# Layer-0 gather phase: moving the batch statistics of the last two hidden blocks into the following trip, with new starting counts for the semaphores around them

A Trainium2 kernel in raw Bass, reviewed for correctness before it was run.

## The reference

~~~python
import numpy as np
import jax
import jax.numpy as jnp
def _softmax(x, axis=-1):
    return jax.nn.softmax(x, axis=axis)
def _gelu(x):
    return jax.nn.gelu(x, approximate=True)
def _silu(x):
    return jax.nn.silu(x)
def _sigmoid(x):
    return jax.nn.sigmoid(x)
def _layernorm(x, axis=-1, eps=1e-05):
    m = jnp.mean(x, axis=axis, keepdims=True)
    v = jnp.var(x, axis=axis, keepdims=True)
    return (x - m) / jnp.sqrt(v + eps)
def _scatter_add(tgt, idx, src, axis=0):
    return tgt.at[idx].add(src)
def _segment_sum(src, seg, n):
    return jax.ops.segment_sum(src, seg, n)
kernel_name = 'mk_gnn_resnorm_d2_gnn_r8_901800'
def setup_inputs(seed: int=0):
    np.random.seed(seed)
    _w = jnp.asarray
    def _rec_inputs():
        import jax
        import jax.numpy as jnp
        _gk = jax.random.key(seed)
        x = -0.0002117 + 1 * jax.random.normal(jax.random.fold_in(_gk, 1), (6250, 512), jnp.float32)
        src = jax.random.randint(jax.random.fold_in(_gk, 2), (100000,), 0, 6250, jnp.int32)
        dst = jax.random.randint(jax.random.fold_in(_gk, 3), (100000,), 0, 6250, jnp.int32)
        _o = jnp.argsort(dst, stable=True)
        src = src[_o]
        dst = dst[_o]
        return (x, src, dst)
    x, src, dst = _rec_inputs()
    def _L0_gnn_setup():
        import jax, jax.numpy as jnp
        import numpy as np
        BN_EPS = 1e-05
        def batch_norm(h, gamma, beta):
            mu = jnp.mean(h, axis=0)
            var = jnp.var(h, axis=0)
            return (h - mu) * jax.lax.rsqrt(var + BN_EPS) * gamma + beta
        key = jax.random.key(seed)
        ks = jax.random.split(key, 6)
        N, E, dim = (6250, 200000, 512)
        hidden = dim * 2
        x = jax.random.normal(ks[0], (N, dim), dtype=jnp.float32)
        edge_index = jax.random.randint(ks[1], (2, E), 0, N, dtype=jnp.int64)
        s1 = 1.0 / np.sqrt(dim)
        s2 = 1.0 / np.sqrt(hidden)
        return {'x': x, 'edge_index': edge_index, 'eps': jnp.float32(0.0), 'W1': jax.random.uniform(ks[2], (dim, hidden), jnp.float32, -s1, s1), 'b1': jnp.zeros((hidden,), jnp.float32), 'g1': jnp.ones((hidden,), jnp.float32), 'be1': jnp.zeros((hidden,), jnp.float32), 'W2': jax.random.uniform(ks[3], (hidden, dim), jnp.float32, -s2, s2), 'b2': jnp.zeros((dim,), jnp.float32), 'g2': jnp.ones((dim,), jnp.float32), 'be2': jnp.zeros((dim,), jnp.float32)}
    _L0_gnn_all = _L0_gnn_setup()
    _L0_gnn_in = {k: v for k, v in _L0_gnn_all.items() if k in ('eps', 'W1', 'b1', 'g1', 'be1', 'W2', 'b2', 'g2', 'be2')}
    del _L0_gnn_all
    def _L1_gnn_setup():
        import jax, jax.numpy as jnp
        import numpy as np
        N_NODES = 2500
        N_EDGES = 18750
        D_IN = 512
        D_OUT = 512
        BN_EPS = 1e-05
        key = jax.random.key(seed)
        k1, k2, k3, k4 = jax.random.split(key, 4)
        x = jax.random.normal(k1, (N_NODES, D_IN), dtype=jnp.float32)
        src = jax.random.randint(k2, (N_EDGES,), 0, N_NODES, dtype=jnp.int64)
        dst = jax.random.randint(k3, (N_EDGES,), 0, N_NODES, dtype=jnp.int64)
        W = jax.random.normal(k4, (D_OUT, D_IN), dtype=jnp.float32) * (1.0 / np.sqrt(D_IN))
        b = jnp.zeros((D_OUT,), dtype=jnp.float32)
        gamma = jnp.ones((D_OUT,), dtype=jnp.float32)
        beta = jnp.zeros((D_OUT,), dtype=jnp.float32)
        return {'x': x, 'src': src, 'dst': dst, 'W': W, 'b': b, 'gamma': gamma, 'beta': beta}
    _L1_gnn_all = _L1_gnn_setup()
    _L1_gnn_in = {k: v for k, v in _L1_gnn_all.items() if k in ('W', 'b', 'gamma', 'beta')}
    del _L1_gnn_all
    return {'x': x, 'src': src, 'dst': dst, 'L0_gnn_eps': _L0_gnn_in['eps'], 'L0_gnn_W1': _L0_gnn_in['W1'], 'L0_gnn_b1': _L0_gnn_in['b1'], 'L0_gnn_g1': _L0_gnn_in['g1'], 'L0_gnn_be1': _L0_gnn_in['be1'], 'L0_gnn_W2': _L0_gnn_in['W2'], 'L0_gnn_b2': _L0_gnn_in['b2'], 'L0_gnn_g2': _L0_gnn_in['g2'], 'L0_gnn_be2': _L0_gnn_in['be2'], 'L1_gnn_W': _L1_gnn_in['W'], 'L1_gnn_b': _L1_gnn_in['b'], 'L1_gnn_gamma': _L1_gnn_in['gamma'], 'L1_gnn_beta': _L1_gnn_in['beta']}
def reference(x, src, dst, L0_gnn_eps, L0_gnn_W1, L0_gnn_b1, L0_gnn_g1, L0_gnn_be1, L0_gnn_W2, L0_gnn_b2, L0_gnn_g2, L0_gnn_be2, L1_gnn_W, L1_gnn_b, L1_gnn_gamma, L1_gnn_beta):
    import jax
    import jax.numpy as jnp
    def _L0_gnn_ref(x, edge_index, eps, W1, b1, g1, be1, W2, b2, g2, be2):
        import jax, jax.numpy as jnp
        import numpy as np
        BN_EPS = 1e-05
        def batch_norm(h, gamma, beta):
            mu = jnp.mean(h, axis=0)
            var = jnp.var(h, axis=0)
            return (h - mu) * jax.lax.rsqrt(var + BN_EPS) * gamma + beta
        N = x.shape[0]
        src, dst = (edge_index[0], edge_index[1])
        agg = jax.ops.segment_sum(x[src], dst, num_segments=N)
        h = (1.0 + eps) * x + agg
        h = jax.nn.relu(batch_norm(h @ W1 + b1, g1, be1))
        h = h @ W2 + b2
        h = jax.nn.relu(batch_norm(h, g2, be2))
        return x + h
    def _L1_gnn_ref(x, src, dst, W, b, gamma, beta):
        import jax, jax.numpy as jnp
        import numpy as np
        N_NODES = 2500
        N_EDGES = 18750
        D_IN = 512
        D_OUT = 512
        BN_EPS = 1e-05
        n = x.shape[0]
        agg = jax.ops.segment_sum(x[src], dst, num_segments=n)
        indeg = jax.ops.segment_sum(jnp.ones(dst.shape, dtype=x.dtype), dst, num_segments=n)
        h = jnp.where(indeg[:, None] > 0, agg, x)
        h = jnp.einsum('nd,od->no', h, W) + b
        h = jax.nn.relu(h)
        mean = jnp.mean(h, axis=0)
        var = jnp.var(h, axis=0)
        h = (h - mean) * jax.lax.rsqrt(var + BN_EPS) * gamma + beta
        return h
    edge_index = jnp.stack([src, dst])
    x = _layernorm(x + _L0_gnn_ref(x, edge_index, L0_gnn_eps, L0_gnn_W1, L0_gnn_b1, L0_gnn_g1, L0_gnn_be1, L0_gnn_W2, L0_gnn_b2, L0_gnn_g2, L0_gnn_be2), axis=-1)
    x = _layernorm(x + _L1_gnn_ref(x, src, dst, L1_gnn_W, L1_gnn_b, L1_gnn_gamma, L1_gnn_beta), axis=-1)
    return x
_drawn_inputs = setup_inputs
def setup_inputs(seed=0):
    import zlib
    import numpy as np
    out = dict(_drawn_inputs(seed))
    spreads = {'L0_gnn_b1': (0.0, 0.8),
     'L0_gnn_g1': (1.0, 0.2),
     'L0_gnn_be1': (0.0, 0.1),
     'L0_gnn_b2': (0.0, 0.8),
     'L0_gnn_g2': (1.0, 0.2),
     'L0_gnn_be2': (0.0, 0.1),
     'L1_gnn_b': (0.0, 0.686),
     'L1_gnn_gamma': (1.0, 0.2),
     'L1_gnn_beta': (0.0, 0.1)}
    factors = {}
    for name, (base, spread) in spreads.items():
        noise = np.random.default_rng([zlib.crc32(name.encode()), seed]).standard_normal(out[name].shape)
        drawn = base * np.exp(spread * noise) if base else spread * noise
        out[name] = jnp.asarray(drawn.astype(out[name].dtype))
    for name, factor in factors.items():
        out[name] = (out[name] * factor).astype(out[name].dtype)
    return out
~~~

## The kernel before

This version passed the check below.

Parts that the change does not touch are left out, as marked.

~~~python
import concourse.bass as bass
from concourse import mybir
from contextlib import ExitStack
F32 = mybir.dt.float32
F32R = mybir.dt.float32r
BF16 = mybir.dt.bfloat16
I16 = mybir.dt.int16
I32 = mybir.dt.int32
ALU = mybir.AluOpType
ACT = mybir.ActivationFunctionType
AX = mybir.AxisListType
BN_EPS = 1e-05
LN_EPS = 1e-05
P = 128
class Shapes:
    def __init__(self, n, d, e, h):
        self.N, self.D, self.E, self.H = n, d, e, h
        self.NT = max(k for k in range(1, P + 1) if n % (2 * k) == 0 and (n // (2 * k)) % 2 == 1)
        self.TILES = n // self.NT
        self.PAIRS = self.TILES // 2
        self.W = 2 * self.NT
        self.STEP_TILES = max(k for k in range(1, 6) if self.TILES % k == 0)
# ... lines 23 to 57 left out
class PhaseSemaphores:
# ... lines 59 to 61 left out
    def __call__(self, name):
        self.sems.append(self.nc.alloc_semaphore(f"{self.label}_{name}"))
# ... lines 64 to 67 left out
class Setup:
    def __init__(self, nc, z, m, sem, at, room):
        self.nc, self.z, self.m = nc, z, m
        T, R = z.TILES, z.ROW_BLOCKS
# ... lines 72 to 138 left out
    def sync(self, sp):
        z, m = self.z, self.m
        R = z.ROW_BLOCKS
# ... lines 142 to 175 left out
    def gpsimd(self, pool):
        nc, z, m = self.nc, self.z, self.m
        T, R = z.TILES, z.ROW_BLOCKS
# ... lines 179 to 195 left out
        pool.wait_ge(self.first_known, 1)
        nc.gpsimd.sem_inc(self.waited, 1)
    def tensor(self, pe):
        nc, z, m = self.nc, self.z, self.m
        T, R = z.TILES, z.ROW_BLOCKS
# ... lines 201 to 236 left out
    def vector(self, dve):
        nc, z, m = self.nc, self.z, self.m
        T, R = z.TILES, z.ROW_BLOCKS
# ... lines 240 to 321 left out
        link(nc.vector.tensor_scalar(m.self_weight[:], self.eps_in[:], 1.0, None, ALU.add))
        nc.vector.sem_inc(self.control_ready, 1)
def gather_phase(nc, z, m, layer):
    KM = z.KH if layer == 0 else z.KD
    OWN_PARTS = 16 * len(sprayed(z.NT))
    SPLIT = z.SPLIT[layer]
    WINDOW = z.WINDOW
    SPLIT_AT, ORDER = z.split_places(layer), z.order(layer)
    WHOLE_AT = [p for p in range(WINDOW) if p not in SPLIT_AT]
    HALVES = KM // 2
    USES = z.PAIRS * z.ALL_GROUPS
    S = z.SLOTS[layer]
    BLOCKS, PART = z.CHUNKS // S, z.CHUNKS % S
    ENDS = -(-S // z.BLOCK)
    EARLY_SLOTS = S // 2 // z.BLOCK * z.BLOCK
    assert S <= P and ORDER[-1] in WHOLE_AT
    PER_TILE = WINDOW // 2
    USED_START = PER_TILE + 1
    w_hi, w_lo = (m.w1_hi, m.w1_lo) if layer == 0 else (m.w3_hi, m.w3_lo)
    W_PARTS = z.KD * z.H // z.D if layer == 0 else 1
    table = m.x_d if layer == 0 else m.x1_d
    stats, bn_tmp = (m.stats1, m.bn_tmp1) if layer == 0 else (m.stats3, m.bn_tmp3)
    TURN_AT = 7 if layer == 0 else 8
    PIECE = 6 if layer == 0 else 3
    PIECES = KM * 3 * z.KD // PIECE
    PIECE_AT = {14 + n * 22 // 15 if layer == 0 else 16 + n: n for n in range(PIECES)}
    assert len(PIECE_AT) == PIECES and max(PIECE_AT) <= 2 * WINDOW
    EARLY = 4 if layer == 0 else 2
    assert EARLY <= SPLIT
    with ExitStack() as ctx:
        sb = lambda name, shape, dt=F32: ctx.enter_context(nc.sbuf_tensor(f"{name}_{layer}", shape, dt))
        sem = PhaseSemaphores(nc, ctx, f"gather{layer}")
        two = lambda name: [sem(f"{name}{h}") for h in range(2)]
        if layer == 0:
            ctx.enter_context(nc.sbuf_tensor("more_slots", [P, S - z.W2_SLOTS, z.D], F32))
            m.need[0] = sb("need", m.need_shape(S), I32)
            ring = nc.alloc_sbuf_tensor_at("ring", [P, S * z.D], F32, offset=m.slots_at)
            setup = Setup(nc, z, m, sem, m.slots_at + z.W2_SLOTS * z.D * 4, (S - z.W2_SLOTS) * z.D * 4)
            assert EARLY_SLOTS <= z.W2_SLOTS
        else:
            ring = m.ring
        rows_hi, rows_lo = sb("rows_hi", [P, SPLIT, z.D], F32R), sb("rows_lo", [P, SPLIT, z.D], F32R)
        select = [sb(f"select{h}", [P, WINDOW - SPLIT, z.NT]) for h in range(2)]
        select_r = [sb(f"select_r{h}", [P, SPLIT, z.NT], F32R) for h in range(2)]
        local = [sb(f"local{h}", [P, WINDOW]) for h in range(2)]
        sums = [sb(f"sums{h}", [z.NT, z.D]) for h in range(2)]
        sumsT_hi = sb("sumsT_hi", [P, z.KD, z.W], F32R)
        sumsT_lo = sb("sumsT_lo", [P, z.KD, z.W], F32R)
        if layer == 0:
            hidden = m.hidden
        else:
            edge_count = m.column[:, 0:z.NT].bitcast(BF16).rearrange("p (c n) -> p c n", n=z.NT)
# ... lines 374 to 391 left out
        product_out = sem("product_out")
        out_done = sem("out_done")
        stats_done = sem("stats_done")
        last_stats = sem("last_stats")
        counted = two("counted")
# ... lines 397 to 409 left out
        AHEAD = 1 if layer == 0 else 0
        PRODUCT_BANKS = 2
# ... lines 412 to 433 left out
        with nc.Block(name=f"gather{layer}") as block:
            @block.sync
            def _(sp):
# ... lines 437 to 457 left out
                for n in range(2):
                    sp.wait_ge(part_in[n], sp.snap(16 * z.PARTS // 2 * rounds + 16))
                    nc.sync.sem_inc(ended, 1)
                if layer == 0:
                    for q in range(2):
                        load_part(1, q)
                    for n in range(2):
                        sp.wait_ge(part_in[n], sp.snap(16 * z.PARTS // 2 * rounds + 32))
                        nc.sync.sem_inc(ended, 1)
                if layer == 1:
                    groups = sp.value_load(m.groups, min_val=1, max_val=z.ALL_GROUPS)
                    sp.wait_ge(used, tile_done(groups * z.PAIRS - 1, 1))
                    nc.sync.sem_inc(ended, 1)
                    sp.wait_ge(split_lo, 2 * SPLIT * z.PAIRS * groups + EARLY)
                    nc.sync.sem_inc(ended, 1)
                    for b in range(len(m.own[1])):
                        for out, from_ in m.loads_ahead(1, b):
                            sp.dma_start(out, from_).then_inc(m.own_ahead[1][b], 16)
            @block.gpsimd
            def _(pool):
# ... lines 478 to 481 left out
                def gather(c):
                    nc.gpsimd.indirect_dma_start(
                        slot(c % S), None, table, bass.IndirectOffsetOnAxis(ap=index_of(c), axis=0)
                    ).then_inc(gathered[c % S], 16)
                def gather_block(r, b):
                    q = min(b // z.PART_BLOCKS[layer], z.PARTS - 1)
                    if b == q * z.PART_BLOCKS[layer]:
                        landings = pool.snap(r * (16 * z.PARTS // 2) + 16 * (q // 2 + 1))
                        pool.wait_ge(part_in[q % 2], landings)
                        nc.gpsimd.sem_inc(waited, 1)
                    end_of_block = min((b + 1) * S, z.CHUNKS)
                    for a in range(b * S, end_of_block, z.BLOCK):
                        e = min(a + z.BLOCK, end_of_block)
                        at = b * ENDS + a % S // z.BLOCK
                        end = pool.value_load(m.need[layer][:, at:at + 1], min_val=0, max_val=2 * WINDOW * z.ALL_GROUPS)
                        pool.wait_ge(used, (end + 1) // 2 + USED_START + r * (PER_TILE * 2 * z.ALL_GROUPS))
                        nc.gpsimd.sem_inc(waited, 1)
                        for c in range(a, e):
                            gather(c)
# ... lines 501 to 504 left out
                if layer == 0:
                    pool.wait_ge(setup.src_done, 2)
                    pool.wait_ge(setup.table_out, 16)
                    pool.wait_ge(setup.vecs_done, 1)
                    pool.wait_ge(setup.control_ready, 1)
                    nc.gpsimd.sem_inc(waited, 1)
                for c in range(EARLY_SLOTS, S):
                    gather(c)
                rounds = pool.value_load(m.rounds, min_val=1, max_val=z.PAIRS)
                begin = pool.alloc_register(f"pool_begin{layer}")
                pool.reg_mov(begin, 1)
                with pool.Fori(0, rounds) as r:
                    with pool.If_eq(begin, 0):
                        gather_block(r, 0)
                    for b in range(1, BLOCKS + (PART > 0)):
                        gather_block(r, b)
                    pool.reg_mov(begin, 0)
            @block.vector
            def _(dve):
                nc.vector.sem_inc(lo_done, 1)
                nc.vector.sem_inc(stats_done, 1)
                if layer == 0:
                    nc.vector.sem_inc(split_lo, AHEAD)
                if layer == 0:
                    setup.vector(dve)
                groups = dve.value_load(m.groups, min_val=1, max_val=z.ALL_GROUPS)
                before = dve.alloc_register(f"dve_before{layer}")
                dve.reg_mov(before, 0)
                nc.vector.memset(m.bank(1), 0.0).then_inc(agg_zeroed, 1)
                nc.vector.memset(sums[1][:], 0.0).then_inc(own_in[1], OWN_PARTS)
                nc.vector.memset(sums[0][:], 0.0).then_inc(sums_done[0], 1)
                dve.wait_ge(agg_zeroed, 1)
                def low_weight(n, from_, hi, lo):
                    dve.wait_ge(weights_hi, n)
                    nc.vector.tensor_tensor(flat(lo), from_, flat(hi).bitcast(F32), ALU.subtract
                                            ).then_inc(weights_lo, 1)
                def selection(v, h, tile, first):
                    dve.wait_ge(used, tile_done_before(v, h))
                    base = m.tile_bases[:, bass.ds(tile + 1, 1)]
                    nc.vector.tensor_scalar(local[h][:, 0:WINDOW - 1], m.dst_t[:, bass.ds(first, WINDOW - 1)], base, None,
                                            ALU.subtract).then_inc(local_done[h], 1)
                    nc.vector.tensor_scalar(local[h][:, WINDOW - 1:], m.dst_t[:, bass.ds(first + (WINDOW - 1), 1)], base,
                                            m.shift[:, 0:1], ALU.subtract, ALU.add).then_inc(local_done[h], 1)
                    dve.wait_ge(local_done[h], 2 * v + 2)
                    split_local = local[h][:, 1:2 * SPLIT + 1].rearrange("p (k two) -> p k two", two=2)[:, :, 0:1]
                    nc.vector.tensor_tensor(select_r[h][:], m.column_ps[:, None, :].broadcast_to([P, SPLIT, z.NT]),
                                            split_local.broadcast_to([P, SPLIT, z.NT]), ALU.is_equal
# ... lines 552 to 572 left out
                def read_sums(reads, tile, h):
                    dve.wait_ge(own_in[h], OWN_PARTS * reads + OWN_PARTS)
                    dve.wait_ge(used, tile_done(reads, 0) if h == 0 else tile_done_before(reads, 1))
                    dve.wait_ge(turned, reads + (2 if h == 0 else 1))
                    if layer == 0:
                        weight = m.self_weight[0:z.NT, :]
                    else:
                        nc.vector.tensor_scalar(lone[h][:], count_ps[0:z.NT, bass.ds(tile, 1)], 0.0, None,
                                                ALU.is_equal).then_inc(lone_done, 1)
                        dve.wait_ge(lone_done, 2 * reads + (2 if h == 0 else 1))
                        weight = lone[h][:]
                    nc.vector.scalar_tensor_tensor(sums[h][:], sums[h][:], weight, m.bank(h)[0:z.NT, :], ALU.mult,
                                                   ALU.add).then_inc(sums_done[h], 1)
                def low_part(job):
                    dve.wait_ge(product_done, HALVES * job + 1)
                    for b in range(2):
                        dve.wait_ge(hi_done, 2 * job + b + 1)
                        half = slice(b * z.KD // 2, (b + 1) * z.KD // 2)
                        nc.vector.tensor_tensor(
                            sumsT_lo[:, half, :], turn_ps[:, b, 0:z.W * z.KD // 2].rearrange("p (k n) -> p k n", n=z.W),
                            sumsT_hi[:, half, :].bitcast(F32), ALU.subtract).then_inc(lo_done, 1)
                def statistics(job, pair, a, b):
                    for k in range(a, b):
                        dve.wait_ge(out_done, KM * job + k + 1)
                        from_ = hidden[:, k, :] if layer == 0 else m.h3T[:, k, bass.ds(pair * z.W, z.W)]
                        last = nc.vector.bn_stats(stats[:, k, bass.ds(pair * 6, 6)], from_)
                    return last
                if layer == 1:
                    nc.vector.tensor_copy(m.column_ps, m.column[:, 0:z.NT]).then_inc(agg_zeroed, 1)
                    dve.wait_ge(agg_zeroed, 2)
                    low_weight(1, flat(w3_ps), m.w3_hi[:], m.w3_lo[:])
                selection(0, 0, 0, first_chunk(dve, 0, 0))
                if layer == 0:
                    dve.wait_ge(weights_hi, 1)
                    for n in range(W_PARTS):
                        at = slice(n * z.D, (n + 1) * z.D)
                        nc.vector.tensor_tensor(flat(m.w1_lo[:])[:, at], m.weight_in[:, at],
                                                flat(m.w1_hi[:])[:, at].bitcast(F32), ALU.subtract).then_inc(weights_lo, 1)
                else:
                    dve.wait_ge(counts_zeroed, 1)
                first0 = dve.alloc_register(f"dve_first{layer}")
                dve.reg_mov(first0, first_chunk(dve, 0, 0))
                low_rows(0, 0, dve.snap(first0, min_val=0, max_val=z.CHUNKS - WINDOW + 1), 0, EARLY)
                with dve.Fori(0, z.PAIRS) as i:
                    with dve.Fori(0, groups) as g:
                        v = of_use(dve, i, groups, g)
                        pair = dve.snap(before, min_val=0, max_val=z.PAIRS - 1)
                        first = dve.snap(first0, min_val=0, max_val=z.CHUNKS - WINDOW + 1)
                        next_pair = within(dve, (v + 1) // groups, z.PAIRS, "v counts below pairs times groups")
                        if layer == 1:
                            low_rows(v, 0, first, EARLY, SPLIT)
                        read_sums(v, tiles(pair, 1), 1)
                        second = first_chunk(dve, tiles(i, 1), g)
                        if layer == 0:
                            low_rows(v, 0, first, 4, 6)
                            low_part(v)
                            low_rows(v, 0, first, 6, SPLIT)
                            selection(v, 1, tiles(i, 1), second)
                            low_rows(v, 1, second, 0, 6)
                            read_sums(v, tiles(i, 0), 0)
                        else:
                            counts(v, 0)
                            low_part(v)
                            selection(v, 1, tiles(i, 1), second)
                            low_rows(v, 1, second, 0, SPLIT)
                            read_sums(v, tiles(i, 0), 0)
                            counts(v, 1)
                        following = first_chunk(dve, tiles(next_pair, 0), dve.snap((v + 1) % groups))
                        selection(v + 1, 0, tiles(next_pair, 0), following)
                        if layer == 0:
                            low_rows(v, 1, second, 6, SPLIT)
                            statistics(v, pair, 0, 4)
                            low_rows(v + 1, 0, following, 0, 2)
                            statistics(v, pair, 4, 6)
                            low_rows(v + 1, 0, following, 2, EARLY)
                            statistics(v, pair, 6, KM).then_inc(stats_done, 1)
                        else:
                            low_rows(v + 1, 0, following, 0, EARLY)
                            statistics(v, pair, 0, KM).then_inc(stats_done, 1)
                        dve.reg_mov(first0, following)
                        dve.reg_mov(before, i)
                uses = dve.snap(groups * z.PAIRS)
                read_sums(uses, tiles(z.PAIRS - 1, 1), 1)
                low_part(uses)
                if layer == 0:
                    low_weight(2, m.weight_in[:], m.w2_hi[:], m.w2_lo[:])
                for k in range(KM):
                    statistics(uses, z.PAIRS - 1, k, k + 1).then_inc(last_stats, 1)
                    if k:
                        dve.wait_ge(last_stats, k)
                        nc.vector.bn_aggr(bn_tmp[:, k - 1, 0:2], stats[:, k - 1, :])
                dve.wait_ge(last_stats, KM)
                nc.vector.bn_aggr(bn_tmp[:, KM - 1, 0:2], stats[:, KM - 1, :])
            @block.tensor
            def _(pe):
                nc.tensor.sem_inc(used, USED_START)
                nc.tensor.sem_inc(split_used, SPLIT)
                nc.tensor.sem_inc(turned, 1)
                nc.tensor.sem_inc(product_done, 1)
                if layer == 0:
                    setup.tensor(pe)
                groups = pe.value_load(m.groups, min_val=1, max_val=z.ALL_GROUPS)
                per_pair = pe.value_load(m.per_pair, min_val=0, max_val=z.CHUNKS)
                last_place = pe.value_load(m.last_place, min_val=WINDOW - 2, max_val=WINDOW - 1)
                def agg(h):
                    return m.bank(h)[0:z.NT, :]
# ... lines 679 to 681 left out
                def scatter(i, v, g, tile, h, between):
                    tile_use = pe.snap(2 * v + h)
                    first = first_chunk(pe, tile, g)
                    begin = pe.snap(i * per_pair + first + 1)
                    pe.wait_ge(sums_done[h], v + 1)
                    pe.wait_ge(select_done[h], 2 * v + 2)
                    for n, p in enumerate(ORDER):
# ... lines 689 to 699 left out
                        else:
                            if n + 1 == WINDOW and layer == 1:
                                pe.wait_ge(counted[h], v + 1)
                                for c in range(2):
                                    nc.tensor.matmul(count_ps[0:z.NT, bass.ds(tile, 1)], edge_count[:, c, :],
                                                     m.ones[:, 0:1], start=False, stop=c == 1, skip_group_check=True)
                            place = last_place if p + 1 == WINDOW else p
# ... lines 707 to 711 left out
                        if h * WINDOW + n + 1 in PIECE_AT:
                            product(v, PIECE_AT[h * WINDOW + n + 1])
                def turn(job, bank=None):
                    pe.wait_ge(lo_done, 2 * job + 1)
                    for h in range(2):
                        pe.wait_ge(sums_done[h], job + 1)
                    if bank is not None:
                        at = within(pe, bank * m.BANK, 2 * m.BANK, "bank 1 or 2")
                        clear(m.psum[0:z.NT, bass.ds(at, 1)])
                    for k in range(z.KD):
                        for h in range(2):
# ... lines 723 to 726 left out
                parts = [(w, s, k) for k in range(z.KD) for w, s in ((w_hi, sumsT_hi), (w_hi, sumsT_lo), (w_lo, sumsT_hi))]
                def product(job, piece):
                    if piece == 0:
                        pe.wait_ge(lo_done, 2 * job + 3)
                        pe.wait_ge(weights_lo, W_PARTS)
                    for n in range(piece * PIECE, (piece + 1) * PIECE):
                        o, part = divmod(n, len(parts))
                        b = o // 2
                        if o % 2 == 0 and part == 0:
                            pe.wait_ge(product_out, HALVES * job + b + 1)
                        w, s, k = parts[part]
                        last = nc.tensor.matmul(prod_ps(b)[:, (o % 2) * z.W:(o % 2 + 1) * z.W], w[:, k, o * P:(o + 1) * P],
# ... lines 739 to 753 left out
                with pe.Fori(0, z.PAIRS) as i:
                    pe.wait_ge(sums_done[0], i * groups + 1)
                    clear(agg(0)[:, 0:1])
                    pe.reg_mov(cleared, 1)
                    with pe.Fori(0, groups) as g:
                        v = of_use(pe, i, groups, g)
                        scatter(i, v, g, tiles(i, 0), 0, lambda: turn(v, pe.snap(cleared, min_val=1, max_val=2)))
                        scatter(i, v, g, tiles(i, 1), 1, lambda: None)
                        pe.reg_mov(cleared, 2)
                uses = pe.snap(groups * z.PAIRS)
                turn(uses)
                pe.wait_ge(product_out, HALVES * uses + 1)
                pe.wait_ge(weights_lo, W_PARTS)
                for _ in range(14):
                    nc.tensor.matmul(prod_ps(0)[:, 0:z.D], w_hi[:, 0, 0:P], w_hi[:, 0, 0:z.D], start=True, stop=True)
                for piece in range(PIECES):
                    product(uses, piece)
                if layer == 0:
                    for _ in range(14):
                        nc.tensor.matmul(m.bank(2)[:, 0:z.D], w_hi[:, 0, 0:P], w_hi[:, 0, 0:z.D], start=True, stop=True)
            @block.scalar
            def _(act):
                nc.scalar.sem_inc(product_out, PRODUCT_BANKS)
                if layer == 0:
                    nc.scalar.sem_inc(m.hidden_stored, 16)
                    setup.scalar(act)
                    act.wait_ge(setup.weight_in, 16 * z.KD)
                    nc.scalar.activation(flat(m.w1_hi[:]), m.weight_in[:], ACT.Copy).then_inc(weights_hi, 1)
                    act.wait_ge(setup.control_ready, 1)
                groups = act.value_load(m.groups, min_val=1, max_val=z.ALL_GROUPS)
                per_pair = act.value_load(m.per_pair, min_val=0, max_val=z.CHUNKS)
                before = act.alloc_register(f"act_before{layer}")
                act.reg_mov(before, 0)
                def load_own(v, tile, h):
                    act.wait_ge(turned, v + 2)
                    for a, b in sprayed(z.NT):
                        act.dma_start(sums[h][a:b, :], table[bass.ds(tile * z.NT + a, b - a), :]).then_inc(own_in[h], 16)
                def high_part(job):
                    act.wait_ge(turned, job + 2)
                    act.wait_ge(product_done, HALVES * job + 1)
                    for b in range(2):
                        nc.scalar.activation(
# ... lines 796 to 804 left out
                        high = nc.scalar.activation(rows_hi[:, k, :], of_chunk(act, first, SPLIT_AT[k]), ACT.Copy)
                        if layer == 0:
                            high = nc.scalar.activation(high_ps.bitcast(F32R), of_chunk(act, first, SPLIT_AT[k]),
                                                        ACT.Copy)
                        high.then_inc(split_hi, 1)
                def read_product(job, pair, b, last=False):
                    if layer == 0 and b == 0:
                        act.wait_ge(m.hidden_stored, 16 * job + 16)
                        act.wait_ge(stats_done, job + 1)
                    act.wait_ge(product_done, HALVES * job + b + 2)
                    for o in (2 * b, 2 * b + 1):
                        from_ = prod_ps(b)[:, (o % 2) * z.W:(o % 2 + 1) * z.W]
                        if layer == 0:
                            nc.scalar.activation(hidden[:, o, :], from_, ACT.Identity,
                                                 bias=m.b1[:, o:o + 1]).then_inc(out_done, 1)
                        else:
                            nc.scalar.activation(m.h3T[:, o, bass.ds(pair * z.W, z.W)], from_, ACT.Relu,
                                                 bias=m.b3[:, o:o + 1]).then_inc(out_done, 1)
                    act.wait_ge(out_done, KM * job + 2 * b + 2)
                    nc.scalar.sem_inc(product_out, 1)
                    if layer == 0 and b == HALVES - 1 and not last:
                        act.dma_start(m.hidden_d[bass.ds(pair * P, P), :], hidden.rearrange("p k n -> p (k n)")
                                      ).then_inc(m.hidden_stored, 16)
                if layer == 0:
                    act.wait_ge(weights_lo, W_PARTS)
                    for k in range(z.KH):
                        act.dma_start(m.weight_in[:, k * z.D:(k + 1) * z.D], m.w2_d[k * P:(k + 1) * P, :]
                                      ).then_inc(weights_in, 16)
                else:
                    for k in range(z.KD):
                        act.dma_start(w3_in[:, k * z.D:(k + 1) * z.D], m.w3_d[k * P:(k + 1) * P, :]
                                      ).then_inc(weights_in, 16)
                    act.wait_ge(weight_turned, 1)
                    nc.scalar.activation(flat(m.w3_hi[:]), flat(w3_ps), ACT.Copy).then_inc(weights_hi, 1)
                first0, begin0 = act.alloc_register(f"act_first{layer}"), act.alloc_register(f"act_begin{layer}")
                act.reg_mov(first0, first_chunk(act, 0, 0))
                act.reg_mov(begin0, first0)
                MOST = z.CHUNKS - WINDOW + 1
                high_rows(act.snap(begin0, min_val=0, max_val=MOST), 0, 0, act.snap(first0, min_val=0, max_val=MOST), 0, EARLY)
                with act.Fori(0, z.PAIRS) as i:
                    with act.Fori(0, groups) as g:
                        v = of_use(act, i, groups, g)
                        pair = act.snap(before, min_val=0, max_val=z.PAIRS - 1)
                        first = act.snap(first0, min_val=0, max_val=MOST)
                        begin = act.snap(begin0, min_val=0, max_val=z.PAIRS * z.CHUNKS)
                        high_rows(begin, v, 0, first, EARLY, 6)
                        second = first_chunk(act, tiles(i, 1), g)
# ... lines 852 to 854 left out
                        if layer == 0:
                            high_rows(begin, v, 0, first, 6, SPLIT)
                            high_rows(begin1, v, 1, second, 0, 4)
                            load_own(v, tiles(i, 1), 1)
                            read_product(v, pair, 0)
                            high_rows(begin1, v, 1, second, 4, 7)
                            read_product(v, pair, 1)
                            high_rows(begin1, v, 1, second, 7, SPLIT)
                        else:
                            high_rows(begin1, v, 1, second, 0, SPLIT)
                            load_own(v, tiles(i, 1), 1)
                            read_product(v, pair, 0)
                        next_pair = within(act, (v + 1) // groups, z.PAIRS, "v counts below pairs times groups")
                        following = first_chunk(act, tiles(next_pair, 0), act.snap((v + 1) % groups))
                        round_of = within(act, next_pair % z.PAIRS, z.PAIRS - 1, "a remainder")
                        following_begin = within(act, round_of * per_pair + following, z.PAIRS * z.CHUNKS, "chunks landed")
                        if layer == 0:
                            high_rows(following_begin, v + 1, 0, following, 0, 2)
                            read_product(v, pair, 2)
                            high_rows(following_begin, v + 1, 0, following, 2, EARLY)
                            read_product(v, pair, 3)
                        else:
                            high_rows(following_begin, v + 1, 0, following, 0, EARLY)
                            read_product(v, pair, 1)
                        act.reg_mov(first0, following)
                        act.reg_mov(begin0, following_begin)
                        act.reg_mov(before, i)
                uses = act.snap(groups * z.PAIRS)
                if layer == 0:
                    act.wait_ge(weights_in, 16 * z.KH)
                    act.wait_ge(used, tile_done(uses - 1, 0))
                    nc.scalar.activation(flat(m.w2_hi[:]), m.weight_in[:], ACT.Copy).then_inc(weights_hi, 1)
                high_part(uses)
                for b in range(HALVES):
                    read_product(uses, z.PAIRS - 1, b, last=True)
def batch_norm_constants(nc, z, m, dve_sem, act_sem, dve, act, gamma, beta, scale, bias, blocks, tmp):
    if dve is not None:
# ... lines 892 to 904 left out
def hidden_phase(nc, z, m):
    KK = z.KH // 2
    UNITS = 1 + z.PAIRS // 2
    assert z.PAIRS % 4 == 1 and z.KD == 4
    with ExitStack() as ctx:
        sb = lambda name, shape, dt=F32: ctx.enter_context(nc.sbuf_tensor(name, shape, dt))
# ... lines 911 to 932 left out
        with nc.Block(name="hidden") as block:
# ... lines 934 to 951 left out
            def _(act):
# ... lines 953 to 983 left out
                def read_out(u, b, pairs, to):
                    for o in range(z.KD):
                        act.wait_ge(product_done, z.KD * u + o + 1)
                        nc.scalar.activation(m.h2T[:, o, to], out_ps(b, o, pairs), ACT.Identity,
                                             bias=m.b2[:, o:o + 1]).then_inc(out_done, 1)
                    act.wait_ge(out_done, z.KD * u + z.KD)
                    nc.scalar.sem_inc(product_out[b], 1)
                def prepare_around(u, read):
# ... lines 992 to 1006 left out
            def _(dve):
# ... lines 1008 to 1012 left out
                def first(f):
                    for k in range(KK):
# ... lines 1015 to 1018 left out
                        nc.vector.tensor_tensor(act_lo[f][:, 0, k, :], m.hidden[:, f * KK + k, :],
                                                act_hi[f][:, 0, k, :].bitcast(F32), ALU.subtract
                                                ).then_inc(lo_done[f] if k == KK - 1 else first_lo, 1)
                def statistics(u, o):
                    dve.wait_ge(out_done, z.KD * u + o + 1)
                    for a in range(2):
                        pair = 2 * u - 2 + a
# ... lines 1026 to 1031 left out
                for o in range(z.KD):
                    dve.wait_ge(out_done, o + 1)
                    nc.vector.bn_stats(m.stats2[:, o, (z.PAIRS - 1) * 6:], m.h2T[:, o, last_columns])
                low_part(1, 1)
# ... lines 1036 to 1040 left out
                for o in range(z.KD):
                    statistics(UNITS - 1, o).then_inc(stats_done, 1)
                    if o:
                        dve.wait_ge(stats_done, o)
                        nc.vector.bn_aggr(m.bn_tmp2[:, o - 1, 0:2], m.stats2[:, o - 1, :])
                dve.wait_ge(stats_done, z.KD)
                nc.vector.bn_aggr(m.bn_tmp2[:, z.KD - 1, 0:2], m.stats2[:, z.KD - 1, :])
            @block.tensor
# ... lines 1049 to 1080 left out
def rows_phase(nc, z, m, layer):
# ... lines 1082 to 1085 left out
    U = z.STEP_TILES
    STEPS = z.TILES // U
    SW = U * z.NT
    PARTS = 16 * len(sprayed(z.NT))
    BANKS = 8
    RING = 8
    N_ACT = U - 2
    LAST = STEPS - 1
    assert RING <= STEPS and z.D % 2 == 0
    with ExitStack() as ctx:
        sb = lambda name, shape, dt=F32: ctx.enter_context(nc.sbuf_tensor(f"{name}_r{layer}", shape, dt))
        sem = PhaseSemaphores(nc, ctx, f"rows{layer}")
        normed = [sb(f"normed{b}", [P, z.KD, SW]) for b in range(2)]
        AHEAD = len(m.own[layer])
# ... lines 1100 to 1133 left out
        with nc.Block(name=f"rows{layer}") as block:
# ... lines 1135 to 1192 left out
            def _(pool):
# ... lines 1194 to 1198 left out
                def moments(i):
                    b = i % 2
                    pool.wait_ge(six_done, U * (i + 1))
                    if i >= 2:
                        pool.wait_ge(offset_done, i - 1)
                    nc.gpsimd.sem_inc(waited, 1)
                    nc.gpsimd.tensor_tensor(both[b][:], six[b][:, :, 1], six[b][:, :, 4], ALU.add)
                    link(nc.gpsimd.tensor_tensor(apart[:], six[b][:, :, 1], six[b][:, :, 4], ALU.subtract))
# ... lines 1207 to 1210 left out
                def norms(i, tiles):
                    pool.wait_ge(offset_done, i + 1)
                    nc.gpsimd.sem_inc(waited, 1)
                    for u in tiles:
                        last = nc.gpsimd.tensor_scalar(rows[i % RING][:, u, :], rows[i % RING][:, u, :],
# ... lines 1216 to 1245 left out
            def _(dve):
# ... lines 1247 to 1268 left out
                def moments(i, u):
                    dve.wait_ge(y_done, i * U + u + 1)
                    nc.vector.bn_stats(six[i % 2][:, u, :], rows[i % RING][:, u, :]).then_inc(six_done, 1)
                def mean_variance(i, u):
                    dve.wait_ge(six_done, i * U + u + 1)
# ... lines 1274 to 1298 left out
def gnn_kernel(nc, x, src, dst, eps, w1, b1, g1, be1, w2, b2, g2, be2, w3, b3, g3, be3, out):
# ... lines 1300 to 1303 left out
    m.src_tab = nc.dram_tensor("src_tab", (P, z.CHUNKS), I32, kind="Internal").ap()
    m.hidden_d = nc.dram_tensor("hidden_d", (z.PAIRS * P, z.KH * z.W), F32, kind="Internal").ap()
    m.x1_d = nc.dram_tensor("x1_d", (z.N, z.D), F32, kind="Internal").ap()
    with ExitStack() as ctx:
        def sb(name, shape, dt=F32, side="left", scope=ctx):
            return scope.enter_context(nc.sbuf_tensor(name, shape, dt, side=side))
        psum = ctx.enter_context(nc.psum_tensor("psum", [P, 8, 512], F32))
        m.hidden_stored = nc.alloc_semaphore("hidden_stored")
# ... lines 1312 to 1337 left out
        m.own_ahead = [[nc.alloc_semaphore(f"own_ahead{layer}_{b}") for b in range(n)] for layer, n in enumerate((2, 4))]
# ... lines 1339 to 1376 left out
_INS = ["x", "src", "dst", "L0_gnn_eps", "L0_gnn_W1", "L0_gnn_b1", "L0_gnn_g1", "L0_gnn_be1", "L0_gnn_W2",
        "L0_gnn_b2", "L0_gnn_g2", "L0_gnn_be2", "L1_gnn_W", "L1_gnn_b", "L1_gnn_gamma", "L1_gnn_beta"]
def kernel(**inputs):
# ... lines 1380 to 1384 left out
    for name in _INS:
# ... lines 1386 to 1388 left out
        args.append(nc.dram_tensor(f"{name}_in", a.shape, mybir.dt.from_np(a.dtype), kind="ExternalInput").ap())
    args.append(nc.dram_tensor("rows_out", arrays["x_in"].shape, F32, kind="ExternalOutput").ap())
# ... lines 1391 to 1393 left out
~~~

## The change

In layer 0 the vector engine ended each trip by waiting for the last two of the eight hidden blocks before it could start the next trip's sums. The change takes blocks 6 and 7 out of that tail and computes their `bn_stats` in the next trip, right after `read_sums(v, tiles(pair, 1), 1)`, so the vector engine feeds the tensor engine sooner. A register `earlier` carries the pair those blocks belong to. A zero fill of `hidden[:, LATE:, :]`, which raises `out_done` by `OUT_START`, gives the first trip something valid to read. Layer 1 keeps its order.

~~~diff
--- before.py
+++ after.py
@@ -345,8 +345,10 @@
     PIECE = 6 if layer == 0 else 3
     PIECES = KM * 3 * z.KD // PIECE
     PIECE_AT = {14 + n * 22 // 15 if layer == 0 else 16 + n: n for n in range(PIECES)}
     assert len(PIECE_AT) == PIECES and max(PIECE_AT) <= 2 * WINDOW
+    LATE = 6 if layer == 0 else KM
+    OUT_START = KM if layer == 0 else 0
     EARLY = 4 if layer == 0 else 2
     assert EARLY <= SPLIT
     with ExitStack() as ctx:
         sb = lambda name, shape, dt=F32: ctx.enter_context(nc.sbuf_tensor(f"{name}_{layer}", shape, dt))
@@ -521,16 +523,20 @@
                     pool.reg_mov(begin, 0)
             @block.vector
             def _(dve):
                 nc.vector.sem_inc(lo_done, 1)
-                nc.vector.sem_inc(stats_done, 1)
+                if layer == 1:
+                    nc.vector.sem_inc(stats_done, 1)
                 if layer == 0:
                     nc.vector.sem_inc(split_lo, AHEAD)
+                    nc.vector.memset(hidden[:, LATE:, :], 0.0).then_inc(out_done, OUT_START)
                 if layer == 0:
                     setup.vector(dve)
                 groups = dve.value_load(m.groups, min_val=1, max_val=z.ALL_GROUPS)
                 before = dve.alloc_register(f"dve_before{layer}")
                 dve.reg_mov(before, 0)
+                earlier = dve.alloc_register(f"dve_earlier{layer}")
+                dve.reg_mov(earlier, 0)
                 nc.vector.memset(m.bank(1), 0.0).then_inc(agg_zeroed, 1)
                 nc.vector.memset(sums[1][:], 0.0).then_inc(own_in[1], OWN_PARTS)
                 nc.vector.memset(sums[0][:], 0.0).then_inc(sums_done[0], 1)
                 dve.wait_ge(agg_zeroed, 1)
@@ -590,11 +596,16 @@
                         half = slice(b * z.KD // 2, (b + 1) * z.KD // 2)
                         nc.vector.tensor_tensor(
                             sumsT_lo[:, half, :], turn_ps[:, b, 0:z.W * z.KD // 2].rearrange("p (k n) -> p k n", n=z.W),
                             sumsT_hi[:, half, :].bitcast(F32), ALU.subtract).then_inc(lo_done, 1)
+                def late_statistics(v, pair):
+                    for k in range(LATE, KM):
+                        dve.wait_ge(out_done, KM * v + k + 1)
+                        last = nc.vector.bn_stats(stats[:, k, bass.ds(pair * 6, 6)], hidden[:, k, :])
+                    last.then_inc(stats_done, 1)
                 def statistics(job, pair, a, b):
                     for k in range(a, b):
-                        dve.wait_ge(out_done, KM * job + k + 1)
+                        dve.wait_ge(out_done, OUT_START + KM * job + k + 1)
                         from_ = hidden[:, k, :] if layer == 0 else m.h3T[:, k, bass.ds(pair * z.W, z.W)]
                         last = nc.vector.bn_stats(stats[:, k, bass.ds(pair * 6, 6)], from_)
                     return last
                 if layer == 1:
@@ -621,8 +632,10 @@
                         next_pair = within(dve, (v + 1) // groups, z.PAIRS, "v counts below pairs times groups")
                         if layer == 1:
                             low_rows(v, 0, first, EARLY, SPLIT)
                         read_sums(v, tiles(pair, 1), 1)
+                        if layer == 0:
+                            late_statistics(v, dve.snap(earlier, min_val=0, max_val=z.PAIRS - 1))
                         second = first_chunk(dve, tiles(i, 1), g)
                         if layer == 0:
                             low_rows(v, 0, first, 4, 6)
                             low_part(v)
@@ -642,18 +655,20 @@
                         if layer == 0:
                             low_rows(v, 1, second, 6, SPLIT)
                             statistics(v, pair, 0, 4)
                             low_rows(v + 1, 0, following, 0, 2)
-                            statistics(v, pair, 4, 6)
+                            statistics(v, pair, 4, LATE)
                             low_rows(v + 1, 0, following, 2, EARLY)
-                            statistics(v, pair, 6, KM).then_inc(stats_done, 1)
                         else:
                             low_rows(v + 1, 0, following, 0, EARLY)
                             statistics(v, pair, 0, KM).then_inc(stats_done, 1)
                         dve.reg_mov(first0, following)
+                        dve.reg_mov(earlier, pair)
                         dve.reg_mov(before, i)
                 uses = dve.snap(groups * z.PAIRS)
                 read_sums(uses, tiles(z.PAIRS - 1, 1), 1)
+                if layer == 0:
+                    late_statistics(uses, dve.snap(earlier, min_val=0, max_val=z.PAIRS - 1))
                 low_part(uses)
                 if layer == 0:
                     low_weight(2, m.weight_in[:], m.w2_hi[:], m.w2_lo[:])
                 for k in range(KM):
@@ -819,9 +834,9 @@
                                                  bias=m.b1[:, o:o + 1]).then_inc(out_done, 1)
                         else:
                             nc.scalar.activation(m.h3T[:, o, bass.ds(pair * z.W, z.W)], from_, ACT.Relu,
                                                  bias=m.b3[:, o:o + 1]).then_inc(out_done, 1)
-                    act.wait_ge(out_done, KM * job + 2 * b + 2)
+                    act.wait_ge(out_done, OUT_START + KM * job + 2 * b + 2)
                     nc.scalar.sem_inc(product_out, 1)
                     if layer == 0 and b == HALVES - 1 and not last:
                         act.dma_start(m.hidden_d[bass.ds(pair * P, P), :], hidden.rearrange("p k n -> p (k n)")
                                       ).then_inc(m.hidden_stored, 16)
~~~

## The check

The check is the build for the chip, then a run in the instruction-level simulator with its race detector on. The run must end, and the outputs must be finite and agree with the reference within bounds. The ways it can end:

A. it passes
B. a data race: two accesses to the same memory (SBUF, PSUM or DRAM) that nothing orders, a PSUM bank conflict among them
C. a semaphore race: a wait that different increments can meet, or an increment or clear that is not ordered with a wait and can change what the wait sees
D. deadlock or hang: instructions wait on each other for ever, whether the build finds the cycle, the simulator stops, or the run times out
E. NaN or inf turns up in an output or on the way
F. wrong values: finite, but they differ from the reference by more than the check allows
G. a read of memory that was never written or still holds another tile's data, or an access out of bounds
H. the build refuses the kernel: no space, an operand or instruction that the hardware rules do not allow, or a check of the builder such as low-precision accumulation
I. the chip stops the program with an error

## The review, before the run

Real numbers: N = 6250 gives NT = 125, PAIRS = 25, W = 250. In layer 0, KM = 8, HALVES = 4, LATE = 6 and OUT_START = 8. In layer 1, KM = LATE = 4 and OUT_START = 0.

**`out_done`.** The memset adds 8 and each job adds 8 from the scalar engine.
- Job j, block k therefore lands at 8 + 8j + k + 1, which is what `statistics` and `read_product` now wait for.
- `late_statistics(v)` waits for `KM * v + k + 1`. This equals 8 + 8(v-1) + k + 1, so it names job v-1.
- At v = 0 the waits are 7 and 8, and the memset alone meets them.
- Scalar increments cannot mix with the memset's. `read_product(0, .., 0)` first waits `stats_done >= 1`, which only `late_statistics(0)` gives, after the memset's increment.
- A multi-count `then_inc` on a memset already exists (`own_in[1], OWN_PARTS`).

**`stats_done`.** The starting increment is gone in layer 0, and `late_statistics(v)` brings the count to v + 1. The scalar engine waits `job + 1` at b = 0. The call after the loop brings it to uses + 1, which `read_product(uses, .., 0)` needs. Layer 1 keeps its starting increment and never waits on this semaphore.

**`hidden` reuse.** Job v overwrites the buffer only after `stats_done >= v + 1` and `hidden_stored >= 16v + 16`.
- The counted instruction is the last late `bn_stats` of job v-1. Blocks 0 to 5 precede it on the same in-order queue.
- The old code relied on the same FIFO argument, with one increment for eight reads.
- The store DMA only reads.
- The memset write is ordered before the scalar writes through the first late pass.

**Pair index.** At trip end, `reg_mov(earlier, pair)` precedes `reg_mov(before, i)`, so `earlier` is right whether `snap` copies or aliases.
- The next trip uses it for job v's blocks 6 and 7.
- With one group, trip v has pair v-1 and its late pass comes one trip later. The pass after the loop covers pair 23, and the final `statistics` covers pair 24.
- With more groups, partial results are overwritten in job order, as before.
- The dummy zero statistics at pair 0 are overwritten too.
- The largest offset is 24*6 + 6 = 150.

**Aggregation.** `bn_aggr` for k = 6 and 7 follows the `last_stats` waits, and the late writes come earlier on the same queue.

**Deadlock.** `late_statistics(v)` needs `read_product(v-1, .., 3)`, the last product read of the scalar engine's trip v-1.
- The `high_rows` calls before that read pair with `low_rows` up to EARLY, which stay in the vector engine's trip v-1.
- Its product needs piece 15, placed at 14 + 330//15 = 36. That is inside `scatter(v-1, .., 1)`, whose selection and low rows also belong to the vector engine's trip v-1.
- `turn(v)` needs `sums_done[1]` from `read_sums(v, .., 1)`, which comes before the new wait.
- The scalar engine's new dependency in trip v, `stats_done`, comes from that late pass, which waits only on trip v-1 work. There is no cycle.
- The tail after the loop has the same order.

**Reads before writes.** Blocks 6 and 7 are zero at trip 0, and the vector engine waits on the memset's count before reading them. `bn_stats` of zeros is finite.

**Layer 1.** `late_statistics` closes over `hidden` but is never called there. `earlier` is set and unused.

**Numerics.** The same `bn_stats` run on the same data, so the values do not change.

**Least trusted place.** The memset of `hidden[:, LATE:, :]` now runs before `setup.vector(dve)`. If the unseen setup code borrowed `m.hidden` as scratch, this write would race with it. The visible call gives setup its space from the slot ring (`m.slots_at + z.W2_SLOTS * z.D * 4`), so this is unlikely. Second is one more long-lived vector register per layer. Third is any unshown wait on `out_done` that missed the offset, although the visible waits were all adapted.

Chances: A 89%, B 3%, C 2%, D 2%, E 0.5%, F 1%, G 0.5%, H 1.5%, I 0.5%.

Forecast: A.

## The result

The version passed the check. It also gave the right result on a Trainium2 chip.

## Which parts matter

Each of these was run through the same check:

- the change without its part at lines 656 to 823 (from `low_part(uses)`) of the kernel before: failed with a data race ("PsumBankConflict: PSUM bank conflict (core 0): PE WRITE(psum) and the earlier Activation READ(psum) both use PSUM bank 4, partitions 0-31, and nothing orders them: the earlier instruction is Activation instruction #57 and engine PE is only synchronized with Activation instructions through #51. Two engines may not access one 2048-byte PSUM bank within the same 32-partition quadrant at the same time, reads included and whether or not their bytes overlap (here partitions 0-127 on Activation and 0-127 on PE): the bank is one single-ported RAM per partition a")

## Why

The riskiest place is `out_done`, whose counting base moves in layer 0. The memset of `hidden[:, LATE:, :]` adds `OUT_START` = 8, and each job adds 8 more from the scalar engine. Block k of job j is therefore finished at 8 + 8j + k + 1. Both `statistics` and `read_product` now carry the offset. `late_statistics(v)` carries none, because `KM * v + k + 1` equals 8 + 8(v-1) + k + 1, which is block k of job v-1.

The run with a part left out decides what the offset in `read_product` does. The part holds two edits: the call of `late_statistics(uses, ...)` before `low_part(uses)`, and `OUT_START` in `act.wait_ge(out_done, OUT_START + KM * job + 2 * b + 2)`. That wait stands before `nc.scalar.sem_inc(product_out, 1)`, which tells the tensor engine that it may write the product bank again.

Without the offset the wait asks for 8j + 2b + 2, at most 8j + 8. The memset and the jobs before j already give 8 + 8j. For job 0 the targets are 2, 4, 6 and 8, and the count is 8 before the first read. The wait then never covers the reads of its own job, and the release can overtake them. The Trainium skill, page "PSUM — Partial Sum Buffer", says that an increment on a sequencer instruction does not signal that earlier engine instructions have completed.

The tool's report agrees: PE writes PSUM bank 4 against an earlier Activation read, with PE synchronized through instruction #51 and the read at #57. The other half of the part cannot explain this, since it acts after the loop, where it adds two statistics and one `stats_done` increment. In layer 1 `OUT_START` is 0 and the added call is skipped, so the conflict belongs to layer 0.

The same wait at b = 3 asks for 8 + 8j + 8 and stands before `act.dma_start(m.hidden_d[...], hidden...)`. It also keeps that store from reading `hidden` too early. A slip there was not reported separately.

The next place is the reuse of `hidden`. The scalar engine overwrites it for job v after `act.wait_ge(stats_done, job + 1)`. The starting increment is gone in layer 0, and `late_statistics(v)` gives the count v + 1 after it has read blocks 6 and 7 of job v-1. Blocks 0 to 5 were read earlier on the same queue. With the old starting increment kept, this wait would be met one job too early (not run); `read_product` also waits on `product_done`, whose product needs `low_part(v)`, which follows the late statistics on the vector queue.

After the loop, `late_statistics(uses, ...)` gives the last job its `uses + 1`. Without that call the count would end at `uses`, and `read_product(uses, ...)` would wait for ever. The run above stopped at the bank conflict first, so this end is not shown.

The pair index holds because `dve.reg_mov(earlier, pair)` precedes `dve.reg_mov(before, i)`. In trip v, `pair` belongs to job v, and trip v+1 reads it as `earlier`. The opposite order would put the late statistics in a wrong column if `snap` aliases the register (not run).

In trip 0 the two late blocks are zeros from the memset, and the waits for 7 and 8 are met by its increment. The statistics of that job land at pair 0 and are overwritten by those of the real job.

The evidence does not settle whether the change saves time. It also does not show what the other hunks would do if each were left out.

## On a chip

The version gave the right result on a Trainium2 chip, so little stays open for this shape and these inputs. By the Trainium skill, page "PSUM — Partial Sum Buffer", the hardware neither arbitrates nor stalls on a bank collision but ends the run with an error status, and colliding reads mostly return wrong data. The order kept by the wait in `read_product` therefore matters on the chip too; a chip run without that offset is not shown.

## The review in hindsight

The forecast was right, and the deciding step was the count of `out_done`: "Job j, block k therefore lands at 8 + 8j + k + 1, which is what `statistics` and `read_product` now wait for." The run with a part left out confirms that the offset in `read_product` is needed. The counts of `stats_done`, with `uses + 1` for the job after the loop, were also right.

There is one real gap. The review never says what the wait in `read_product` protects. It treats the wait as one more place for the offset and does not follow it to `nc.scalar.sem_inc(product_out, 1)`, the release of a PSUM bank to the tensor engine, or to the store of `hidden` at b = 3. PSUM banks do not appear in its list, although the failed run broke there.

Its ranking of the least trusted places put the early memset first and an unshown wait on `out_done` without the offset only third. The printed lines show what a missed offset costs: the wait would be met by the memset's 8 and the earlier jobs, and the bank would be released early. The review's note that the visible waits were all adapted is correct.

## What to carry to other kernels

When a change moves the starting count of a semaphore, list every wait on it and recompute each target in the new base. If the count was raised, a wait left in the old base can be met too early, and what it protected can become a race, which may lie in another buffer than the one being changed. If the count was lowered, such a wait can be met too late or wait for ever.
For each such wait, read the lines after it. If one of them is a bare increment that hands a PSUM bank to another engine, the increment by itself does not mean completion and the wait or an explicit drain has to supply it, as the Trainium skill's page "PSUM — Partial Sum Buffer" explains for increments on sequencer instructions.
